# A change to a kernel

A Trainium2 kernel in raw Bass. Each change is traced through the code before it is run; then its result is given, and at the end why.

## The kernel

This version passes the check below. Parts that the changes do not touch are left out, as marked.

~~~python
from contextlib import ExitStack
import numpy as np
import concourse.bass as bass
from concourse import mybir
ALU = mybir.AluOpType
ACT = mybir.ActivationFunctionType
F32 = mybir.dt.float32
I32 = mybir.dt.int32
AX_X = mybir.AxisListType.X
P = 128
EPS = 1e-5
ALPHA = 0.2
# ... lines 13 to 15 left out
STEPS = {
    "tensor": [
        ("b_res", 1), ("b_bcast", 1), ("q_ffn2", 2), ("b_pturn", 1), ("q_scatter", 2), ("b_att", 1),
        ("m_xbc_a", 3), ("a_turn", 0), ("m_xbc_b", 3), ("m_da", 3), ("g_turn", 2), ("a_mlp1.0", 0),
        ("g_proj", 2), ("a_mlp1.1", 0), ("g_bcast", 2), ("m_cum_col", 3), ("a_fc.0", 0), ("a_fc.1", 0),
        ("a_bcast", 0), ("m_cb", 3), ("g_pturn", 2), ("q_route", 1), ("m_xrow", 3), ("g_att", 2),
        ("a_att.0", 0), ("a_att.1", 0), ("q_gather", 1), ("q_ffn1.0", 1), ("m_y.0", 3), ("m_y.1", 3),
        ("a_uturn", 0), ("q_ffn1.1", 1), ("m_yturn", 3), ("a_mlp2", 0), ("m_out", 3), ("m_turn", 2),
        ("b_proj", 0), ("m_z", 2),
    ],
    "scalar": [
        ("b_proj", 1), ("m_z", 3), ("m_dt_exp", 3), ("b_exp", 1), ("b_pturn", 1), ("b_att", 1), ("b_elu_b", 1),
        ("a_turn", 0), ("m_xbc_a", 3), ("m_xbc_b", 3), ("g_turn", 2), ("g_proj", 2), ("a_mlp1", 0),
        ("m_silu", 3), ("g_exp", 2), ("g_pturn", 2), ("a_factors", 0), ("q_route", 1), ("a_fcol", 0),
        ("m_xrow", 3), ("m_decay.0", 3), ("g_att", 2), ("a_att", 0), ("q_gather", 1), ("m_decay.1", 3),
        ("a_elu_b", 0), ("m_yturn", 3), ("q_gelu_a", 1), ("m_gated", 3), ("a_mlp2", 0), ("m_turn", 2),
        ("q_gelu_c", 1),
    ],
    "vector": [
        ("q_ffn2", 2), ("b_proj", 1), ("a_stats", 0), ("b_mask", 1), ("b_lrelu", 1), ("b_max", 1),
        ("q_scatter", 2), ("m_gate", 3), ("b_pturn", 1), ("q_x2", 2), ("g_stats", 2), ("a_norm", 0),
# ... lines 37 to 50 stand in the diff
        ("a_load", 0), ("m_spread", 3), ("a_residual", 0), ("m_store", 3),
    ],
}
def log1p_coefficients(degree):
    nodes = (1 + np.cos(np.pi * (np.arange(64) + 0.5) / 64)) / 18
    root = np.sqrt(nodes)
    return [float(c) for c in np.polynomial.polynomial.polyfit(nodes, np.arctanh(root) / root, degree)]
def gnn_ffn_mamba_kernel(nc, x, adj, mlp1_w, mlp1_b, mlp2_w, mlp2_b, W_fc, a_fc, W_hand, a_hand,
                         wr, br, w1, b1, w2, b2, gW, ga, W_in, conv_w, conv_b, dt_bias, A_log, D_skip,
                         norm_w, W_out, W_lin, b_lin, out):
    B, N, D = x.shape
    H = mlp1_w.shape[1]
    F = w1.shape[1]
    DI = W_out.shape[0]
    NH = D_skip.shape[0]
    HD = DI // NH
    DS = (conv_w.shape[0] - DI) // 2
    TAPS = conv_w.shape[1]
    U = N // P
    KD = D // P
    KH = H // P
    KF = F // P
    KI = DI // P
    KX = KI + 1
    TOPK = max(1, int(0.5 * N)) - 1
    PAD = TAPS - 1
# ... lines 77 to 80 left out
    with ExitStack() as ctx:
        def sb(name, shape, dt=F32):
            return ctx.enter_context(nc.sbuf_tensor(name, shape, dt))
# ... lines 84 to 100 left out
        w_in = sb("w_in", [P, KD, W_in.shape[1]])
        w_conv = sb("w_conv", [P, KX, TAPS])
        c_conv = sb("c_conv", [P, KX])
# ... lines 104 to 112 left out
        earlier = sb("earlier", [P, U, N])
# ... lines 114 to 173 left out
        pick = sb("pick", [P, U, P])
        pickT = sb("pickT", [P, N])
        selT = sb("selT", [P, KD, P])
        ga_ = sb("ga_", [P, KF, P])
        gsq = sb("gsq", [P, KF, P])
# ... lines 179 to 185 stand in the diff
        bT = sb("bT", [DS, N])
        cT = sb("cT", [DS, N])
        dt_raw = sb("dt_raw", [P, U * NH])
        dt_a = sb("dt_a", [P, U * NH])
        dt_e = sb("dt_e", [P, U * NH])
# ... lines 191 to 196 left out
        cumcol = sb("cumcol", [P, U, NH])
        cumB = sb("cumB", [P, NH, N])
        dec0 = sb("dec0", [P, NH, N])
        dec1 = sb("dec1", [P, NH, P])
# ... lines 201 to 215 left out
        M0, M1, M2 = bank("M0"), bank("M1"), bank("M2")
        def two(b):
            return b[:, :].rearrange("p (u n) -> p u n", u=2)
        def rows1(half, u, extra=0):
            return (A0, A1)[u][:, 0:D + extra] if half == 0 else A2[:, u * D:(u + 1) * D]
        NAMES = """a_stats a_rstd a_xn a_xT_ps a_xT  q_stats q_rstd q_xn
            g_stats g_rstd g_xn g_xT_ps g_xT  m_stats m_rstd m_xn m_xT_ps m_xT
            o1_ps o1_ready h1_ps h1_a h1_b f1_ready fb_ps top_ready gcol_ready
            arg_ready args_ready fac_ready bd_ready low_ready p1_ready y1_ps r1_ready e1_ready e1m_ready
            e1x_ready u1_ready u1T_ps z1_ready o2_ps o2_ready x1_ready
            b_h_ps b_hp b_fc b_fb_ps b_sc b_lr b_nmax b_pr b_pT_ps b_pT b_rr b_y_ps b_ea b_eb b_ec b_ue
            res_ps v1_ready
            g_h_ps g_hp g_fc g_fb_ps g_sc g_lr g_nmax g_pr g_pT_ps g_pT g_rr g_y_ps g_ea g_eb g_ue
            wsum_ready w_ps wrow_ready wcol_ready counts_ready rank_ready pick_ready sel_ps sel_ready
            up_ps ga_ready gsq_ready gpl_ready gq_ready gt_ready gl_ready yff_ps yff_ready sc_ps xs_ready
# ... lines 231 to 237 stand in the diff
        x0_loaded = sem("x0_loaded")
        cum_stored = sem("cum_stored")
        cum_spread = sem("cum_spread")
        out_stored = sem("out_stored")
# ... lines 242 to 248 stand in the diff
        a_gat_b = yg
        w_out_s = dec0[:, 0:KI, 0:D]
        w_outT = dec0[:, KI:KI + KD + 2, 0:D]
        w_lin_s = ygT[:, 0:KD, 0:D]
        a_log_s = dt_a[:, 0:NH]
        with nc.Block() as setup:
# ... lines 255 to 259 left out
            loads.append((adj_i.bitcast(I32), adj.rearrange("(u p) n -> p u n", p=P)))
# ... lines 261 to 274 left out
            loads.append((w_conv[:], conv_w.rearrange("(k p) t -> p k t", p=P)))
# ... lines 276 to 285 left out
            loads.append((c_conv[:], col(conv_b, KX)))
# ... lines 287 to 295 left out
            def _(sp):
                with nc.allow_non_contiguous_dma("parameters, once"):
                    for dst, src in loads:
                        sp.dma_start(dst, src).then_inc(LD, 16)
# ... lines 300 to 326 left out
            def _(v):
# ... lines 328 to 335 left out
                done(nc.vector.tensor_scalar(adj_f, adj_i.bitcast(I32), 0, None, ALU.is_gt))
                settle()
                done(nc.vector.tensor_scalar(mask0[:], adj_f, -1.0, NEG, ALU.add, ALU.mult))
                settle()
                done(nc.vector.tensor_reduce(rs["g"][:], adj_f, AX_X, ALU.add))
# ... lines 341 to 345 left out
                for u in range(U):
                    done(nc.vector.tensor_scalar(mask1[:, u, :], mask0[:, u, :], nmax["g"][:, u:u + 1], None, ALU.add))
# ... lines 348 to 366 left out
                    v.wait_ge(PEs, m + 1)
                    done(nc.vector.tensor_copy(w_outT[:, 2 * m:2 * m + 2, :].rearrange("p a n -> p (a n)"),
                                               (A0, A1)[m][:, :]))
                v.wait_ge(PEs, KD + 1)
                for t in range(KI):
# ... lines 372 to 378 stand in the diff
                act.wait_ge(LD, 16 * len(loads))
                nc.scalar.activation(dt_e[:, 0:NH], a_log_s, ACT.Exp).then_inc(AC, 1)
            @setup.tensor
            def _(pe):
                pe.wait_ge(LD, 16 * len(loads))
# ... lines 384 to 391 left out
                for t in range(KI):
                    for m in range(KD):
                        last = nc.tensor.matmul((M0, M1)[t // 2][:, (t % 2) * D:(t % 2 + 1) * D],
# ... lines 395 to 397 left out
        def turns(eng, name, steps):
# ... lines 399 to 401 left out
            def turn(t):
                for step, lag in order:
                    b = t - lag
                    if not (isinstance(b, int) and not 1 <= b <= B):
# ... lines 406 to 412 left out
        def parts(name, step, count):
            return {f"{name}.{i}": lambda b, i=i: step(b, i) for i in range(count)}
        def nth(b, per, i):
            return b * per - (per - i)
        def before(eng, semaphore, b):
            if not (isinstance(b, int) and b < 2):
                eng.wait_ge(semaphore, b - 1)
        block = ctx.enter_context(nc.Block())
        @block.sync
        def _(sp):
            def a_load(b):
                before(sp, S["a_xn"], b)
                sp.dma_start(x_in[:], x[b - 1].rearrange("(u p) d -> p u d", p=P)).then_inc(x_loaded, 16)
            def a_residual(b):
# ... lines 427 to 432 stand in the diff
                sp.dma_start(cumB[:], cum_dram.partition_broadcast(P)).then_inc(cum_spread, 16)
            def m_store(b):
                sp.wait_ge(S["x4_ready"], b)
                sp.dma_start(out[b - 1].rearrange("(u p) d -> p u d", p=P), x4[:]).then_inc(out_stored, 16)
            turns(sp, "sync", dict(a_load=a_load, a_residual=a_residual, m_spread=m_spread, m_store=m_store))
            sp.wait_ge(cum_stored, 16 * B)
            sp.wait_ge(out_stored, 16 * B)
        @block.gpsimd
        def _(pool):
# ... lines 442 to 444 left out
            def gate(semaphore, b, part=0):
                after(semaphore, b)
                c = GATES.setdefault((semaphore.name, part), len(GATES))
                nc.gpsimd.tensor_tensor(gate_cols[:, c:c + 1], ones[:, 0:1], ones[:, 0:1], ALU.add)
            def rstd_of(k):
                def step(b):
                    after(S[f"{k}_stats"], nth(b, 2, 2))
                    nc.gpsimd.tensor_tensor(var[k][:], mv[k][:, :, 1], epsilon[:], ALU.add).then_inc(S[f"{k}_rstd"], 1)
                    after(S[f"{k}_rstd"], nth(b, 2, 1))
                    nc.gpsimd.tensor_tensor(rstd[k][:], var[k][:], power[:], ALU.pow).then_inc(S[f"{k}_rstd"], 1)
                return step
            def a_elu_a(b):
                gate(S["e1_ready"], b)
                nc.gpsimd.tensor_scalar(e1m[:], e1[:], 1.0, None, ALU.min).then_inc(S["e1m_ready"], 1)
            def clip(k):
                def step(b):
                    gate(S[f"{k}_ea"], b)
                    nc.gpsimd.tensor_scalar(eb[k][:], ea[k][:], 1.0, None, ALU.min).then_inc(S[f"{k}_eb"], 1)
                return step
            def q_turn(b):
                if not (isinstance(b, int) and b < 2):
                    gate(S["x2_ready"], b - 1)
                after(S["q_xn"], b)
                nc.gpsimd.tensor_tensor(xs[:], x1[:], xn["q"][:], ALU.add).then_inc(S["xs_ready"], 1)
            def q_gelu_b(b):
                gate(S["gsq_ready"], b)
                nc.gpsimd.tensor_scalar(gpl[:], gsq[:], GELU_CUBE, 1.0, ALU.mult, ALU.add).then_inc(S["gpl_ready"], 1)
            def m_turn(b):
                if not (isinstance(b, int) and b < 2):
                    gate(out_stored, 16 * (b - 1))
                after(S["m_xn"], b)
                nc.gpsimd.tensor_tensor(x3b[:], x3[:], c_lin[:, None, :].to_broadcast([P, U, D]),
                                        ALU.add).then_inc(S["x3b_ready"], 1)
            def m_dt(b):
                after(S["dt_copied"], b)
                nc.gpsimd.tensor_tensor(dt_a[:], dt_raw[:], c_dt[:, :, :].rearrange("p u h -> p (u h)"),
                                        ALU.add).then_inc(S["dt_a_ready"], 1)
            CHAIN = 13
            def m_dt_log(b):
                gate(S["dt_e_ready"], b)
                w = dt_w
                links = [
                    lambda: nc.gpsimd.tensor_tensor(w[0][:], dt_e[:], twos[:], ALU.add),
# ... lines 488 to 491 left out
                    lambda: nc.gpsimd.tensor_tensor(w[5][:], w[4][:], log_c[:, 3, :], ALU.add),
                    lambda: nc.gpsimd.tensor_tensor(w[6][:], w[5][:], w[3][:], ALU.mult),
                    lambda: nc.gpsimd.tensor_tensor(w[7][:], w[6][:], log_c[:, 2, :], ALU.add),
                    lambda: nc.gpsimd.tensor_tensor(w[8][:], w[7][:], w[3][:], ALU.mult),
                    lambda: nc.gpsimd.tensor_tensor(w[9][:], w[8][:], log_c[:, 1, :], ALU.add),
                    lambda: nc.gpsimd.tensor_tensor(w[10][:], w[9][:], w[3][:], ALU.mult),
                    lambda: nc.gpsimd.tensor_tensor(w[11][:], w[10][:], log_c[:, 0, :], ALU.add),
# ... lines 499 to 501 left out
                for i, link in enumerate(links):
                    if i:
                        pool.wait_ge(S["dt_chain"], nth(b, CHAIN, i))
                    link().then_inc(S["dt_chain"], 1)
                after(S["dt_chain"], b * CHAIN)
                nc.gpsimd.tensor_tensor(dt[:, :, :].rearrange("p u h -> p (u h)"), w[12][:], dt_p[:],
                                        ALU.add).then_inc(S["dt_ready"], 1)
            def m_da(b):
# ... lines 510 to 523 stand in the diff
                nc.gpsimd.tensor_tensor(xdt[:, :, :].rearrange("p u (h d) -> p (u h) d", h=NH), heads,
                                        dt8[:, :, :].rearrange("p u h -> p (u h)")[:, :, None]
                                        .to_broadcast([P, U * NH, HD]), ALU.mult).then_inc(S["xdt_ready"], 1)
                after(S["xdt_ready"], b)
                for u in range(U):
                    last = nc.gpsimd.tensor_tensor(xr[:, u, :].rearrange("p (h d) -> p h d", h=NH),
                                                   xr[:, u, :].rearrange("p (h d) -> p h d", h=NH),
                                                   d_row[:, :, None].to_broadcast([P, NH, HD]), ALU.mult)
                last.then_inc(S["dx_ready"], 1)
            def m_rms(b):
                gate(S["ss_ready"], b)
                nc.gpsimd.tensor_scalar(ms[:], ss[:], 1.0 / DI, 4.0 * EPS, ALU.mult, ALU.add)\
                    .then_inc(S["rms_ready"], 1)
                after(S["rms_ready"], nth(b, 2, 1))
                nc.gpsimd.tensor_tensor(rms[:], ms[:], power[:], ALU.pow).then_inc(S["rms_ready"], 1)
# ... lines 539 to 545 stand in the diff
            def evac_T(k, src):
                def step(b):
                    act.wait_ge(S[f"{k}_xT_ps"], b)
                    nc.scalar.copy(xT[k][:], two(src)).then_inc(S[f"{k}_xT"], 1)
                return step
            def a_mlp1(b):
                for ps, i, m0 in ((A1, 1, 0), (A2, 2, 2)):
                    act.wait_ge(S["o1_ps"], nth(b, 2, i))
                    for m in (m0, m0 + 1):
                        last = nc.scalar.activation(o1T[:, m, :], ps[:, (m - m0) * N:(m - m0 + 1) * N], ACT.Relu,
                                                    bias=c_mlp1[:, m:m + 1])
                last.then_inc(S["o1_ready"], 1)
            def a_fcol(b):
                act.wait_ge(S["f1_ready"], b)
                for u in range(U):
                    last = nc.scalar.activation(h1[:, u, 0, 0:D], (A0, A1)[u][:, 0:D], ACT.Identity, bias=1.0)
                last.then_inc(S["h1_a"], 1)
            def a_factors(b):
                act.wait_ge(S["gcol_ready"], b)
                nc.scalar.activation(bcol[:], gcol[:], ACT.Exp)
                nc.scalar.activation(dcol[:], gcol[:], ACT.Exp, scale=ALPHA).then_inc(S["bd_ready"], 1)
                act.wait_ge(S["args_ready"], b)
                nc.scalar.activation(fac[:], args[:], ACT.Exp).then_inc(S["fac_ready"], 1)
                act.wait_ge(S["fac_ready"], b)
                act.wait_ge(S["bd_ready"], b)
                for u in range(U):
                    last = nc.scalar.activation(low[:, u, :], fac[:, 1, :], ACT.Copy, scale=dcol[:, u:u + 1])
                last.then_inc(S["low_ready"], 1)
            def a_att(b):
                act.wait_ge(S["r1_ready"], b)
                for half in range(H // D):
                    act.wait_ge(S["y1_ps"], nth(b, 2, half + 1))
                    for u in range(U):
                        last = nc.scalar.activation(e1[:, u, half * D:(half + 1) * D], rows1(half, u), ACT.Exp,
                                                    bias=-1.0, scale=r1[:, u:u + 1])
                last.then_inc(S["e1_ready"], 1)
            def a_elu_b(b):
                act.wait_ge(S["e1m_ready"], b)
                nc.scalar.activation(e1x[:], e1m[:], ACT.Exp, bias=-1.0).then_inc(S["e1x_ready"], 1)
            def a_mlp2(b):
                act.wait_ge(S["o2_ps"], b)
                for m in range(KD):
                    last = nc.scalar.activation(o2T[:, m, :], A1[:, m * N:(m + 1) * N], ACT.Relu,
                                                bias=c_mlp2[:, m:m + 1])
                last.then_inc(S["o2_ready"], 1)
            def proj(k, banks):
                def step(b):
                    act.wait_ge(S[f"{k}_fc"], b)
                    for u in range(U):
                        last = nc.scalar.activation(hp[k][:, u, :], banks[u][:, 0:D], ACT.Identity, bias=1.0)
                    last.then_inc(S[f"{k}_hp"], 1)
                return step
            def softmax(k):
                def step(b):
                    act.wait_ge(S[f"{k}_nmax"], b)
                    for u in range(U):
                        last = nc.scalar.activation(pr[k][:, u, :], lr[k][:, u, :], ACT.Exp,
                                                    bias=nmax[k][:, u:u + 1], accum_out=rs[k][:, u:u + 1])
                    last.then_inc(S[f"{k}_pr"], 1)
                return step
            def pturn(k, ps):
                def step(b):
                    act.wait_ge(S[f"{k}_pT_ps"], b)
                    nc.scalar.copy(pT[k][:], two(ps)).then_inc(S[f"{k}_pT"], 1)
                return step
            def elu_exp(k, ps):
                def step(b):
                    act.wait_ge(S[f"{k}_y_ps"], b)
                    act.wait_ge(S[f"{k}_rr"], b)
                    for u in range(U):
                        last = nc.scalar.activation(ea[k][:, u, :], two(ps)[:, u, :], ACT.Exp, bias=-1.0,
                                                    scale=rr[k][:, u:u + 1])
                    last.then_inc(S[f"{k}_ea"], 1)
                return step
            def b_elu_b(b):
                act.wait_ge(S["b_eb"], b)
                nc.scalar.activation(ec[:], eb["b"][:], ACT.Exp, bias=-1.0).then_inc(S["b_ec"], 1)
            def q_route(b):
                act.wait_ge(S["w_ps"], b)
                nc.scalar.activation(wrow[:], Q0[:, 0:N], ACT.Identity, bias=c_route[:, 0:1])\
                    .then_inc(S["wrow_ready"], 1)
            def q_gather(b):
                act.wait_ge(S["sel_ps"], b)
                nc.scalar.copy(pickT[:], Q0[:, 0:N])
                nc.scalar.copy(selT[:], Q0[:, N:].rearrange("p (k r) -> p k r", k=KD)).then_inc(S["sel_ready"], 1)
            def q_gelu_a(b):
                act.wait_ge(S["ga_ready"], b)
                nc.scalar.activation(gsq[:], ga_[:], ACT.Square).then_inc(S["gsq_ready"], 1)
# ... lines 634 to 647 stand in the diff
                act.wait_ge(S["dt_abs"], b)
                nc.scalar.activation(dt_p[:], dt_a[:], ACT.Relu)
                nc.scalar.activation(dt_e[:], dt_w[13][:], ACT.Exp, scale=-1.0).then_inc(S["dt_e_ready"], 1)
            def m_silu(b):
                act.wait_ge(S["conv"], nth(b, 3, 3))
                before(act, S["ss_ready"], b)
                nc.scalar.activation(th[:], acc[:], ACT.Tanh, scale=0.5).then_inc(S["th_ready"], 1)
            def m_z(b):
                for u in range(U):
                    act.wait_ge(S["z_ps"], nth(b, 3, u + 1))
                    last = nc.scalar.copy(dt_raw[:, u * NH:(u + 1) * NH], (M1, M0)[u][:, D:D + NH])
                    if u == U - 1:
                        last.then_inc(S["dt_copied"], 1)
                    nc.scalar.activation(tz[:, u, 0:D], (M1, M0)[u][:, 0:D], ACT.Tanh, scale=0.5)\
                        .then_inc(S["tz_ready"], 1)
                act.wait_ge(S["z_ps"], nth(b, 3, 3))
                nc.scalar.activation(tz[:, :, D:], two(M2), ACT.Tanh, scale=0.5).then_inc(S["tz_ready"], 1)
            def m_xrow(b):
                for u in range(U):
                    act.wait_ge(S["xr_ps"], nth(b, 2, u + 1))
# ... lines 668 to 676 stand in the diff
                    last = nc.scalar.activation(ysq[:, u, :], yg[:, u, :], ACT.Square, accum_out=ss[:, u:u + 1])
                last.then_inc(S["ss_ready"], 1)
            def m_yturn(b):
                for i, ps in ((1, M0), (2, M1)):
                    act.wait_ge(S["yT_ps"], nth(b, 2, i))
                    last = nc.scalar.copy(ygT[:, 2 * i - 2:2 * i, :], two(ps))
                last.then_inc(S["yT_ready"], 1)
            turns(nc.scalar, "scalar", dict(
                a_turn=evac_T("a", A0), g_turn=evac_T("g", Q0), m_turn=evac_T("m", M0),
                a_mlp1=a_mlp1, a_fcol=a_fcol, a_factors=a_factors, a_att=a_att, a_elu_b=a_elu_b, a_mlp2=a_mlp2,
                b_proj=proj("b", (A0, A2)), g_proj=proj("g", (Q0, Q1)),
                b_exp=softmax("b"), g_exp=softmax("g"), b_pturn=pturn("b", A2), g_pturn=pturn("g", Q1),
# ... lines 689 to 691 left out
                **parts("m_decay", m_decay, 2), m_xrow=m_xrow, m_gated=m_gated, m_yturn=m_yturn))
        @block.vector
        def _(v):
            def stats(k, src, ready):
                def step(b):
                    v.wait_ge(*((x_loaded, 16 * b) if ready is None else (S[ready], b)))
                    for u in range(U):
                        last = nc.vector.bn_stats(bn[k][:, u, :], src[:, u, :])
                    last.then_inc(S[f"{k}_stats"], 1)
                    v.wait_ge(S[f"{k}_stats"], nth(b, 2, 1))
# ... lines 702 to 706 left out
            def norm(k, src):
                def step(b):
                    v.wait_ge(S[f"{k}_rstd"], nth(b, 2, 2))
                    for u in range(U):
                        last = nc.vector.tensor_scalar(xn[k][:, u, :], src[:, u, :], mv[k][:, u, 0:1],
                                                       rstd[k][:, u:u + 1], ALU.subtract, ALU.mult)
                    last.then_inc(S[f"{k}_xn"], 1)
                return step
            def a_fc(b):
                v.wait_ge(S["h1_ps"], nth(b, 2, 1))
                nc.vector.tensor_scalar(h1[:, :, 1, 0:D], two(A2), 1.0, None, ALU.add).then_inc(S["h1_b"], 1)
            def a_fcol(b):
                v.wait_ge(S["h1_ps"], nth(b, 2, 2))
# ... lines 720 to 722 left out
            def a_maxima(b):
# ... lines 724 to 726 left out
                nc.vector.tensor_scalar(arg[:], A2[:, 0:N], top[:, 0:1], 1.0 - ALPHA, ALU.add, ALU.mult)\
                    .then_inc(S["arg_ready"], 1)
                nc.vector.tensor_scalar(gcol[:], f1[:, :, 1], top[:, 0:1], None, ALU.subtract)\
# ... lines 730 to 734 left out
            def a_probs(b):
# ... lines 736 to 740 left out
            def a_att(b):
                v.wait_ge(S["y1_ps"], nth(b, 2, 1))
# ... lines 743 to 745 left out
            def a_elu_c(b):
# ... lines 747 to 754 left out
            def a_uturn(b):
                for i, ps, c in ((1, A2, 0), (2, A0, 2)):
                    v.wait_ge(S["u1T_ps"], nth(b, 2, i))
                    last = nc.vector.scalar_tensor_tensor(out=z1T[:, c:c + 2, :].rearrange("p c n -> p (c n)"), in0=ps[:, :],
                                                   scalar=-1.0, in1=o1T[:, c:c + 2, :].rearrange("p c n -> p (c n)"),
                                                          op0=ALU.add, op1=ALU.add)
# ... lines 761 to 794 left out
            def elu_max(k, ps, e, ready):
                def step(b):
                    v.wait_ge(S[ready], b)
                    for u in range(U):
                        last = nc.vector.scalar_tensor_tensor(out=ue[k][:, u, :], in0=two(ps)[:, u, :],
# ... lines 800 to 803 left out
            def b_x1(b):
                v.wait_ge(S["b_ue"], b)
                v.wait_ge(S["res_ps"], b)
                nc.vector.scalar_tensor_tensor(out=v1[:, :, :].rearrange("p u d -> p (u d)"), in0=A1[:, :], scalar=-1.0,
                                               in1=ue["b"][:, :, :].rearrange("p u d -> p (u d)"), op0=ALU.add,
                                               op1=ALU.add).then_inc(S["v1_ready"], 1)
                v.wait_ge(S["v1_ready"], b)
                v.wait_ge(x0_loaded, 16 * b)
                before(v, S["xs_ready"], b)
                nc.vector.scalar_tensor_tensor(out=x1[:], in0=v1[:], scalar=0.0, in1=x0[:], op0=ALU.max, op1=ALU.add)\
                    .then_inc(S["x1_ready"], 1)
            def g_x3(b):
                v.wait_ge(S["g_ue"], b)
                before(v, S["x3b_ready"], b)
                nc.vector.scalar_tensor_tensor(out=x3[:], in0=ue["g"][:], scalar=-1.0, in1=x2[:], op0=ALU.add,
                                               op1=ALU.add).then_inc(S["x3_ready"], 1)
# ... lines 820 to 826 left out
            def q_route_col(b):
# ... lines 828 to 833 left out
            def q_rank(b):
                v.wait_ge(S["wcol_ready"], b)
                spare = gsq[:, :, :].rearrange("p (a c) r -> p a (c r)", a=4)
                for u in range(U):
                    nc.vector.tensor_scalar(spare[:, 2 * u, :], wrow[:], wcol[:, u:u + 1], None,
                                            ALU.is_gt, ALU.add, accum_out=above[:, u:u + 1])
# ... lines 840 to 845 left out
                nc.vector.tensor_tensor(rank[:], above[:], ties[:], ALU.add).then_inc(S["rank_ready"], 1)
# ... lines 847 to 850 left out
            def q_gelu_a(b):
                for i, ps, k in ((1, Q0, 0), (2, Q1, KF // 2)):
                    v.wait_ge(S["up_ps"], nth(b, 2, i))
                    last = nc.vector.tensor_tensor(ga_[:, k:k + KF // 2, :], ps[:, :].rearrange("p (k r) -> p k r", r=P),
                                                   c_up[:, k:k + KF // 2, None].to_broadcast([P, KF // 2, P]), ALU.add)
# ... lines 856 to 859 left out
            def q_ffn2(b):
                v.wait_ge(S["gt_ready"], b)
                nc.vector.scalar_tensor_tensor(out=gl[:], in0=gt[:], scalar=1.0, in1=ga_[:], op0=ALU.add, op1=ALU.mult)\
                    .then_inc(S["gl_ready"], 1)
            def q_scatter(b):
                v.wait_ge(S["yff_ps"], b)
                nc.vector.tensor_tensor(yff[:], Q0[:, 0:D], c_down[:], ALU.add).then_inc(S["yff_ready"], 1)
            def q_x2(b):
                v.wait_ge(S["sc_ps"], b)
                v.wait_ge(S["xs_ready"], b)
                for u in range(U):
                    last = nc.vector.scalar_tensor_tensor(out=x2[:, u, :], in0=two(Q1)[:, u, :], scalar=wcol[:, u:u + 1],
# ... lines 872 to 886 stand in the diff
                c = acc
                nc.vector.scalar_tensor_tensor(out=xc[:, 0:KI, :], in0=th[:, 0:KI, :], scalar=1.0, in1=c[:, 0:KI, :],
                                               op0=ALU.add, op1=ALU.mult)
                nc.vector.scalar_tensor_tensor(out=bT[:], in0=th[0:DS, KI, :], scalar=1.0, in1=c[0:DS, KI, :],
                                               op0=ALU.add, op1=ALU.mult)
                nc.vector.scalar_tensor_tensor(out=cT[:], in0=th[DS:, KI, :], scalar=1.0, in1=c[DS:, KI, :],
                                               op0=ALU.add, op1=ALU.mult).then_inc(S["xc_ready"], 1)
            def m_scan(b):
                v.wait_ge(S["dA_ps"], b)
                nc.vector.tensor_tensor_scan(cumT[0:NH, :], ones[0:NH, :], M1[0:NH, 0:N], 0.0, ALU.mult, ALU.add)\
# ... lines 897 to 904 stand in the diff
            def m_gate(b):
                for i, (cols, z) in enumerate(((tz[:, 0, 0:D], M1[:, 0:D]), (tz[:, 1, 0:D], M0[:, 0:D]),
                                               (tz[:, :, D:], two(M2)))):
                    v.wait_ge(S["tz_ready"], nth(b, 3, i + 1))
# ... lines 909 to 927 stand in the diff
                nc.vector.tensor_tensor(xr[:, u, :], (M1, M2)[u][:, :], xr[:, u, :], ALU.add)\
                    .then_inc(S["ysum"], 1)
                v.wait_ge(S["ysum"], nth(b, 2, u + 1))
                nc.vector.tensor_tensor(yg[:, u, :], xr[:, u, :], gz[:, u, :], ALU.mult)\
                    .then_inc(S["yg_ready"], 1)
            def m_out(b):
                v.wait_ge(S["out_ps"], b)
                v.wait_ge(S["rms_ready"], nth(b, 2, 2))
                v.wait_ge(S["x3b_ready"], b)
                for u in range(U):
                    last = nc.vector.scalar_tensor_tensor(out=x4[:, u, :], in0=two(M2)[:, u, :], scalar=rms[:, u:u + 1],
                                                          in1=x3b[:, u, :], op0=ALU.mult, op1=ALU.add)
                last.then_inc(S["x4_ready"], 1)
            turns(nc.vector, "vector", dict(
                a_stats=stats("a", x_in, None), q_stats=stats("q", x1, "x1_ready"),
                g_stats=stats("g", x2, "x2_ready"), m_stats=stats("m", x3, "x3_ready"),
                a_norm=norm("a", x_in), q_norm=norm("q", x1), g_norm=norm("g", x2), m_norm=norm("m", x3),
                a_fc=a_fc, a_fcol=a_fcol, a_maxima=a_maxima, a_probs=a_probs, a_att=a_att, a_elu_c=a_elu_c,
                a_uturn=a_uturn, b_proj=fcol("b", (A0, A2)), g_proj=fcol("g", (Q0, Q1)), b_mask=mask("b", A0, mask0),
                g_mask=mask("g", Q0, mask1), b_lrelu=lrelu("b"), g_lrelu=lrelu("g"),
                b_max=rowmax("b"), g_max=rowmax("g"), b_pturn=rowsum("b"),
                g_pturn=rowsum("g"), b_elu_c=elu_max("b", A2, ec, "b_ec"), g_elu_b=elu_max("g", Q1, eb["g"], "g_eb"),
                b_x1=b_x1, g_x3=g_x3, q_route=q_route, q_route_col=q_route_col, q_rank=q_rank,
# ... lines 951 to 957 stand in the diff
            def spread_column(row, column):
                return nc.tensor.transpose(row, column.to_broadcast([P, P]), ident[:])
            def turn_rows(k, ps, freed=None):
                def step(b):
                    pe.wait_ge(S[f"{k}_xn"], b)
                    if freed is not None:
                        before(pe, S[freed], b)
                    for c in range(KD):
                        for u in range(U):
                            last = nc.tensor.transpose(ps[:, c * N + u * P:c * N + (u + 1) * P],
# ... lines 968 to 970 left out
            def a_mlp1(b, i):
                pe.wait_ge(S["a_xT"], b)
                before(pe, S[("v1_ready", "b_ue")[i]], b)
                ps, m0 = ((A1, 0), (A2, 2))[i]
                for m in (m0, m0 + 1):
                    for k in range(KD):
                        last = nc.tensor.matmul(ps[:, (m - m0) * N:(m - m0 + 1) * N],
# ... lines 978 to 996 left out
            def a_att(b, half):
# ... lines 998 to 1005 left out
            def a_uturn(b):
                pe.wait_ge(S["u1_ready"], b)
                for ps, c0 in ((A2, 0), (A0, 2)):
                    for c in (c0, c0 + 1):
                        for u in range(U):
                            last = nc.tensor.transpose(ps[:, (c - c0) * N + u * P:(c - c0) * N + (u + 1) * P],
# ... lines 1012 to 1020 left out
            def proj(k, ready, src, w, banks):
                def step(b):
                    pe.wait_ge(S[ready], b)
                    for u in range(U):
                        for c in range(KD):
                            last = nc.tensor.matmul(banks[u][:, 0:D + 2], src[:, c, u * P:(u + 1) * P], w[:, c, :],
# ... lines 1027 to 1029 left out
            def bcast(k, ps):
                def step(b):
                    pe.wait_ge(S[f"{k}_hp"], b)
                    for u in range(U):
                        last = spread_column(ps[:, N + u * P:N + (u + 1) * P], fc[k][:, u, 1:2])
# ... lines 1035 to 1043 left out
            def pturn(k, ps):
                def step(b):
                    pe.wait_ge(S[f"{k}_pr"], b)
                    for j in range(U):
                        for u in range(U):
                            last = nc.tensor.transpose(ps[:, j * N + u * P:j * N + (u + 1) * P],
# ... lines 1050 to 1052 left out
            def att(k, ps):
                def step(b):
                    pe.wait_ge(S[f"{k}_pT"], b)
                    pe.wait_ge(S[f"{k}_hp"], b)
                    for u in range(U):
                        for j in range(U):
                            last = nc.tensor.matmul(ps[:, u * D:(u + 1) * D], pT[k][:, j, u * P:(u + 1) * P],
# ... lines 1060 to 1062 left out
            def q_route(b):
                pe.wait_ge(S["wsum_ready"], b)
                before(pe, S["g_sc"], b)
# ... lines 1066 to 1077 left out
            def q_ffn1(b, i):
                pe.wait_ge(S["sel_ready"], b)
                if i:
                    before(pe, S["g_ue"], b)
                ps, m0 = ((Q0, 0), (Q1, KF // 2))[i]
                for m in range(m0, m0 + KF // 2):
                    for c in range(KD):
                        last = nc.tensor.matmul(ps[:, (m - m0) * P:(m - m0 + 1) * P], w_up[:, c, m * P:(m + 1) * P],
# ... lines 1086 to 1098 left out
            def xbc_tile(ps, at, k):
                for c in range(KD):
                    last = nc.tensor.matmul(ps[:, at:at + N], w_in[:, c, X0 + k * P:X0 + (k + 1) * P], xT["m"][:, c, :],
                                            start=(c == 0), stop=(c == KD - 1))
                return last
            def m_xbc_a(b):
                pe.wait_ge(S["gz_ready"], nth(b, 3, 1))
                xbc_tile(M1, N, 4).then_inc(S["xbc_ps"], 1)
                pe.wait_ge(S["gz_ready"], nth(b, 3, 3))
                xbc_tile(M2, 0, 0)
                xbc_tile(M2, N, 1).then_inc(S["xbc_ps"], 1)
            def m_xbc_b(b):
                xbc_tile(M0, 0, 2)
                xbc_tile(M0, N, 3).then_inc(S["xbc_ps"], 1)
            def m_z(b):
                pe.wait_ge(S["m_xT"], b)
                for u in range(U):
                    for c in range(KD):
                        last = nc.tensor.matmul((M1, M0)[u][:, 0:D + NH], xT["m"][:, c, u * P:(u + 1) * P],
                                                w_in[:, c, Z0:Z0 + D + NH], start=(c == 0), stop=(c == KD - 1))
                    last.then_inc(S["z_ps"], 1)
                before(pe, S["x4_ready"], b)
                for u in range(U):
                    for c in range(KD):
                        last = nc.tensor.matmul(M2[:, u * D:(u + 1) * D], xT["m"][:, c, u * P:(u + 1) * P],
                                                w_in[:, c, Z1:Z1 + DI - D], start=(c == 0), stop=(c == KD - 1))
# ... lines 1125 to 1131 stand in the diff
            def m_cum_col(b):
                pe.wait_ge(S["cumT_ready"], b)
                for u in range(U):
                    last = nc.tensor.transpose(M1[:, u * P:(u + 1) * P], cumT[:, u * P:(u + 1) * P], ident[:])
                last.then_inc(S["cumc_ps"], 1)
            def m_cb(b):
                pe.wait_ge(S["xc_ready"], b)
                pe.wait_ge(S["cumcol_ready"], b)
                nc.tensor.matmul(M1[:, 0:N], bT[:, 0:P], cT[:, :], start=True, stop=True)
                nc.tensor.matmul(M1[:, N:N + P], bT[:, P:], cT[:, P:], start=True, stop=True).then_inc(S["cb_ps"], 1)
# ... lines 1142 to 1148 stand in the diff
                    last.then_inc(S["xr_ps"], 1)
            def m_y(b, u):
                pe.wait_ge(S["mix_ready"], nth(b, 2, u + 1))
                pe.wait_ge(S["xdt_ready"], b)
                for h in range(NH):
                    for s in range(u + 1):
                        lhsT = dec0[:, h, u * P:(u + 1) * P] if s == 0 else dec1[:, h, :]
                        last = nc.tensor.matmul((M1, M2)[u][:, h * HD:(h + 1) * HD], lhsT,
                                                xdt[:, s, h * HD:(h + 1) * HD], start=(s == 0), stop=(s == u))
                last.then_inc(S["y_ps"], 1)
            def m_yturn(b):
                pe.wait_ge(S["yg_ready"], nth(b, 2, 2))
                for ps, c0 in ((M0, 0), (M1, 2)):
                    for c in (c0, c0 + 1):
                        for u in range(U):
                            last = nc.tensor.transpose(ps[:, (c - c0) * N + u * P:(c - c0) * N + (u + 1) * P],
                                                       yg[:, u, c * P:(c + 1) * P], ident[:])
                    last.then_inc(S["yT_ps"], 1)
            def m_out(b):
                pe.wait_ge(S["yT_ready"], b)
                for u in range(U):
                    for c in range(KI):
                        last = nc.tensor.matmul(M2[:, u * D:(u + 1) * D], ygT[:, c, u * P:(u + 1) * P], w_comb[:, c, :],
                                                start=(c == 0), stop=(c == KI - 1))
                last.then_inc(S["out_ps"], 1)
            turns(nc.tensor, "tensor", dict(
                a_turn=turn_rows("a", A0, "b_sc"), g_turn=turn_rows("g", Q0),
                m_turn=turn_rows("m", M0, "yT_ready"), **parts("a_mlp1", a_mlp1, 2), **parts("a_fc", a_fc, 2),
                a_bcast=a_bcast, **parts("a_att", a_att, H // D), a_uturn=a_uturn,
                a_mlp2=a_mlp2, b_proj=proj("b", "o2_ready", o2T, w_hand, (A0, A2)),
                g_proj=proj("g", "g_xT", xT["g"], w_gat, (Q0, Q1)), b_res=b_res, b_bcast=bcast("b", A0),
                g_bcast=bcast("g", Q0), b_pturn=pturn("b", A2), g_pturn=pturn("g", Q1), b_att=att("b", A2),
                g_att=att("g", Q1), q_route=q_route, q_gather=q_gather, **parts("q_ffn1", q_ffn1, 2),
                q_ffn2=q_ffn2, q_scatter=q_scatter, m_xbc_a=m_xbc_a, m_xbc_b=m_xbc_b, m_z=m_z, m_da=m_da,
                m_cum_col=m_cum_col, m_cb=m_cb, m_xrow=m_xrow, **parts("m_y", m_y, U), m_yturn=m_yturn, m_out=m_out))
# ... lines 1184 to 1187 left out
def kernel(**inputs):
# ... lines 1189 to 1194 left out
    for name in _INS:
        a = _np.ascontiguousarray(inputs[name])
        arrays[f"in_{name}"] = a
        args.append(nc.dram_tensor(f"in_{name}", a.shape, _mybir.dt.from_np(a.dtype), kind="ExternalInput").ap())
    args.append(nc.dram_tensor("out_0", inputs["x"].shape, F32, kind="ExternalOutput").ap())
# ... lines 1200 to 1202 left out
~~~

## The check

Each version is built for the chip and then run in the instruction-level simulator with its race detector on. The run must end, and the outputs must be finite and agree with the reference within bounds. A version can fail by a data race, a semaphore race, a deadlock, NaN or inf, wrong values, a read of memory that it has not written, or a refusal by the build. The simulator fills memory that was never written with NaN and refuses most reads of bytes that still belong to an earlier tile.

## Change 1, to the kernel above

~~~diff
--- before.py
+++ after.py
@@ -37,14 +37,14 @@
         ("b_elu_c", 1), ("g_norm", 2), ("b_x1", 1), ("m_scan", 3), ("q_stats", 1), ("m_conv_b.0", 3),
         ("g_proj", 2), ("m_conv_b.1", 3), ("g_mask", 2), ("m_conv_b.2", 3), ("g_lrelu", 2), ("q_norm", 1),
         ("a_fc", 0), ("m_cum_col", 3), ("g_max", 2), ("m_silu", 3), ("a_fcol", 0), ("q_route", 1),
-        ("g_pturn", 2), ("a_maxima", 0), ("m_decay.0", 3), ("a_probs", 0), ("q_route_col", 1), ("m_cb", 3),
-        ("q_rank", 1), ("a_att", 0), ("m_decay.1", 3), ("m_mix.0", 3), ("m_mix.1", 3), ("a_elu_c", 0),
+        ("g_pturn", 2), ("a_maxima", 0), ("a_probs", 0), ("q_route_col", 1), ("m_cb", 3),
+        ("q_rank", 1), ("a_att", 0), ("m_mix.0", 3), ("m_mix.1", 3), ("a_elu_c", 0),
         ("g_elu_b", 2), ("m_y.0", 3), ("m_y.1", 3), ("a_uturn", 0), ("g_x3", 2), ("m_stats", 2),
         ("q_gelu_a", 1), ("m_norm", 2), ("q_gelu_b", 1), ("m_out", 3),
     ],
     "gpsimd": [
         ("m_dt", 3), ("a_norm", 0), ("m_dt_log", 3), ("b_elu_a", 1), ("g_norm", 2), ("m_da", 3),
-        ("m_conv_a", 3), ("q_norm", 1), ("q_turn", 1), ("m_xrow", 3), ("a_elu_a", 0), ("g_elu_a", 2),
+        ("q_norm", 1), ("q_turn", 1), ("m_xrow", 3), ("a_elu_a", 0), ("g_elu_a", 2),
         ("m_turn", 3), ("m_norm", 2), ("q_gelu_b", 1), ("m_rms", 3),
     ],
     "sync": [
@@ -179,7 +179,7 @@
         gpl = gq = gt = gl = gsq
         yff = sb("yff", [P, D])
         xs = sb("xs", [P, U, D])
-        xbc = sb("xbc", [P, KX, PAD + N])
+        bc_in = sb("bc_in", [P, PAD + N])
         acc = sb("acc", [P, KX, N])
         th = sb("th", [P, KX, N])
         xc = acc
@@ -231,7 +231,7 @@
             x2_ready x3_ready
             xbc_ps xbc_ready acc_ready conv th_ready xc_ready
             dt_copied dt_a_ready dt_abs dt_e_ready dt_chain dt_ready dA_ps cumT_ready cumc_ps cumcol_ready
-            cb_ps cb_ready z_ps tz_ready gz_ready xr_ps xr_ready xdt_ready dx_ready decarg_ready dec_ready mix_ready
+            cb_ps cb_ready z_ps tz_ready gz_ready xr_ps xr_ready xdt_ready dx_ready dec0_ready dec1_ready mix_ready
             y_ps ysum yg_ready ss_ready da_ready rms_ready yT_ps yT_ready out_ps x3b_ready x4_ready"""
         S = {name: sem(name) for name in NAMES.split()}
         x_loaded = sem("x_loaded")
@@ -242,7 +242,7 @@
         consts = sem("consts")
         setup_sem = [sem(f"setup{i}") for i in range(5)]
         DV, PL, PEs, AC, LD = setup_sem
-        adj_i = xbc[:, 0:2, 0:N]
+        adj_i = acc[:, 0:2, :]
         adj_f = th[:, 0:2, :]
         a_fc_b = e1
         a_hand_b = u1
@@ -372,7 +372,7 @@
                     done(nc.vector.tensor_scalar(w_comb[:, t, :], (M0, M1)[t // 2][:, (t % 2) * D:(t % 2 + 1) * D],
                                                  n_col[:, t:t + 1], None, ALU.mult))
                 settle()
-                nc.vector.memset(xbc[:, :, 0:PAD], 0.0).then_inc(consts, 1)
+                nc.vector.memset(bc_in[:, 0:PAD], 0.0).then_inc(consts, 1)
             DV_TURNED = 2 + 3 + U + 2 * (KH + KD + KD) + 2 + 1 + U + KD
             @setup.scalar
             def _(act):
@@ -427,6 +427,7 @@
                 before(sp, S["x1_ready"], b)
                 sp.dma_start(x0[:], x[b - 1].rearrange("(u p) d -> p u d", p=P)).then_inc(x0_loaded, 16)
             def m_spread(b):
+                before(sp, S["dec1_ready"], b)
                 sp.wait_ge(S["cumT_ready"], b)
                 sp.dma_start(cum_dram, cumT[0:NH, :]).then_inc(cum_stored, 16)
                 sp.wait_ge(cum_stored, 16 * b)
@@ -510,14 +511,6 @@
                 after(S["dt_ready"], b)
                 nc.gpsimd.tensor_tensor(dA[:], dt[:], a_row[:], ALU.mult)
                 nc.gpsimd.tensor_scalar(dt8[:], dt[:], 0.125, None, ALU.mult).then_inc(S["da_ready"], 1)
-            def m_conv_a(b):
-                for c, i in ((4, 1), (0, 2), (2, 3)):
-                    gate(S["xbc_ready"], nth(b, 3, i), i)
-                    for k in range(c, min(c + 2, KX)):
-                        last = nc.gpsimd.tensor_scalar(acc[:, k, :], xbc[:, k, PAD:PAD + N],
-                                                       w_conv[:, k, PAD:PAD + 1], c_conv[:, k:k + 1],
-                                                       ALU.mult, ALU.add)
-                last.then_inc(S["acc_ready"], 1)
             def m_xrow(b):
                 after(S["xr_ready"], b)
                 heads = xr[:, :, :].rearrange("p u (h d) -> p (u h) d", h=NH)
@@ -539,7 +532,7 @@
             turns(nc.gpsimd, "gpsimd", dict(
                 a_norm=rstd_of("a"), q_norm=rstd_of("q"), g_norm=rstd_of("g"), m_norm=rstd_of("m"),
                 a_elu_a=a_elu_a, b_elu_a=clip("b"), g_elu_a=clip("g"), q_turn=q_turn, q_gelu_b=q_gelu_b,
-                m_turn=m_turn, m_dt=m_dt, m_dt_log=m_dt_log, m_da=m_da, m_conv_a=m_conv_a, m_xrow=m_xrow,
+                m_turn=m_turn, m_dt=m_dt, m_dt_log=m_dt_log, m_da=m_da, m_xrow=m_xrow,
                 m_rms=m_rms))
         @block.scalar
         def _(act):
@@ -634,14 +627,23 @@
             def q_gelu_c(b):
                 act.wait_ge(S["gq_ready"], b)
                 nc.scalar.activation(gt[:], gq[:], ACT.Tanh, scale=GELU_SCALE).then_inc(S["gt_ready"], 1)
+            def first_tap(k, src):
+                return nc.scalar.activation(acc[:, k, :], src, ACT.Identity, bias=c_conv[:, k:k + 1],
+                                            scale=w_conv[:, k, PAD:PAD + 1])
             def m_xbc_a(b):
+                before(act, S["xc_ready"], b)
                 act.wait_ge(S["xbc_ps"], nth(b, 3, 1))
-                nc.scalar.copy(xbc[:, 4, PAD:], M1[:, N:2 * N]).then_inc(S["xbc_ready"], 1)
+                nc.scalar.copy(bc_in[:, PAD:], M1[:, N:2 * N]).then_inc(S["xbc_ready"], 1)
+                first_tap(4, M1[:, N:2 * N]).then_inc(S["acc_ready"], 1)
+                if not (isinstance(b, int) and b < 2):
+                    act.wait_ge(S["xr_ps"], nth(b, 2, 2))
                 act.wait_ge(S["xbc_ps"], nth(b, 3, 2))
-                nc.scalar.copy(xbc[:, 0:2, PAD:], two(M2)).then_inc(S["xbc_ready"], 1)
+                first_tap(0, M2[:, 0:N])
+                first_tap(1, M2[:, N:]).then_inc(S["acc_ready"], 1)
             def m_xbc_b(b):
                 act.wait_ge(S["xbc_ps"], nth(b, 3, 3))
-                nc.scalar.copy(xbc[:, 2:4, PAD:], two(M0)).then_inc(S["xbc_ready"], 1)
+                first_tap(2, M0[:, 0:N])
+                first_tap(3, M0[:, N:]).then_inc(S["acc_ready"], 1)
             def m_dt_exp(b):
                 act.wait_ge(S["dt_a_ready"], b)
                 nc.scalar.activation(dt_w[13][:], dt_a[:], ACT.Abs).then_inc(S["dt_abs"], 1)
@@ -668,9 +670,14 @@
                     last = nc.scalar.copy(xr[:, u, :], (M2, M0)[u][:, :])
                 last.then_inc(S["xr_ready"], 1)
             def m_decay(b, i):
-                act.wait_ge(S["decarg_ready"], nth(b, 2, i + 1))
-                dec = (dec0, dec1)[i]
-                nc.scalar.activation(dec[:], dec[:], ACT.Exp).then_inc(S["dec_ready"], 1)
+                act.wait_ge(S["cumcol_ready"], b)
+                act.wait_ge(cum_spread, 16 * b)
+                if not (isinstance(b, int) and b < 2):
+                    act.wait_ge(S["y_ps"], nth(b, 2, 2))
+                dec, columns = ((dec0, cumB), (dec1, cumB[:, :, P:]))[i]
+                for h in range(NH):
+                    last = nc.scalar.activation(dec[:, h, :], columns[:, h, :], ACT.Exp, bias=cumcol[:, i, h:h + 1])
+                last.then_inc(S[("dec0_ready", "dec1_ready")[i]], 1)
             def m_gated(b):
                 for u in range(U):
                     act.wait_ge(S["yg_ready"], nth(b, 2, u + 1))
@@ -872,15 +879,19 @@
                                                           in1=xs[:, u, :], op0=ALU.mult, op1=ALU.add)
                 last.then_inc(S["x2_ready"], 1)
             def m_conv_b(b, i):
-                if i == 0:
-                    v.wait_ge(S["acc_ready"], b)
-                else:
+                if i:
                     v.wait_ge(S["conv"], nth(b, 3, i))
                 tap = PAD - 1 - i
-                for k in range(KX):
-                    last = nc.vector.scalar_tensor_tensor(out=acc[:, k, :], in0=xbc[:, k, tap:tap + N],
-                                                          scalar=w_conv[:, k, tap:tap + 1], in1=acc[:, k, :],
-                                                          op0=ALU.mult, op1=ALU.add)
+                late = PAD - tap
+                for part, tiles in ((1, ((4, None),)), (2, ((0, M2[:, 0:N]), (1, M2[:, N:]))),
+                                    (3, ((2, M0[:, 0:N]), (3, M0[:, N:])))):
+                    if i == 0:
+                        v.wait_ge(S["acc_ready"], nth(b, 3, part))
+                    for k, ps in tiles:
+                        src = bc_in[:, tap + late:tap + N] if ps is None else ps[:, 0:N - late]
+                        last = nc.vector.scalar_tensor_tensor(out=acc[:, k, late:], in0=src,
+                                                              scalar=w_conv[:, k, tap:tap + 1], in1=acc[:, k, late:],
+                                                              op0=ALU.mult, op1=ALU.add)
                 last.then_inc(S["conv"], 1)
             def m_silu(b):
                 v.wait_ge(S["th_ready"], b)
@@ -897,8 +908,8 @@
                     .then_inc(S["cumT_ready"], 1)
             def m_cum_col(b):
                 v.wait_ge(S["cumc_ps"], b)
-                nc.vector.tensor_copy(cumcol[:], M1[:, 0:U * P].rearrange("p (u h) -> p u h", u=U)[:, :, 0:NH])\
-                    .then_inc(S["cumcol_ready"], 1)
+                nc.vector.tensor_scalar(cumcol[:], M1[:, 0:U * P].rearrange("p (u h) -> p u h", u=U)[:, :, 0:NH], -1.0,
+                                        None, ALU.mult).then_inc(S["cumcol_ready"], 1)
             def m_cb(b):
                 v.wait_ge(S["cb_ps"], b)
                 nc.vector.tensor_tensor(cb[:], M1[:, 0:N + P], causal[:], ALU.mult).then_inc(S["cb_ready"], 1)
@@ -909,19 +920,12 @@
                     nc.vector.scalar_tensor_tensor(out=cols, in0=cols, scalar=1.0, in1=z, op0=ALU.add,
                                                    op1=ALU.mult).then_inc(S["gz_ready"], 1)
             def m_mix(b, i):
-                v.wait_ge(S["dec_ready"], nth(b, 2, i + 1))
+                v.wait_ge(S[("dec0_ready", "dec1_ready")[i]], b)
                 v.wait_ge(S["cb_ready"], b)
                 dec, c_b = ((dec0, cb[:, None, 0:N]), (dec1, cb[:, None, N:]))[i]
-                nc.vector.tensor_tensor(dec[:], dec[:], c_b.to_broadcast([P, NH, c_b.shape[-1]]), ALU.mult)\
+                nc.vector.scalar_tensor_tensor(out=dec[:], in0=dec[:], scalar=1.0,
+                                               in1=c_b.to_broadcast([P, NH, c_b.shape[-1]]), op0=ALU.min, op1=ALU.mult)\
                     .then_inc(S["mix_ready"], 1)
-            def m_decay(b, i):
-                v.wait_ge(S["cumcol_ready"], b)
-                v.wait_ge(cum_spread, 16 * b)
-                dec, columns = ((dec0, cumB), (dec1, cumB[:, :, P:]))[i]
-                for h in range(NH):
-                    last = nc.vector.tensor_scalar(dec[:, h, :], columns[:, h, :], cumcol[:, i, h:h + 1], 0.0,
-                                                   ALU.subtract, ALU.min)
-                last.then_inc(S["decarg_ready"], 1)
             def m_y(b, u):
                 v.wait_ge(S["dx_ready"], b)
                 v.wait_ge(S["y_ps"], nth(b, 2, u + 1))
@@ -951,7 +955,7 @@
                 q_gelu_a=q_gelu_a, q_gelu_b=q_gelu_b,
                 q_ffn2=q_ffn2, q_scatter=q_scatter, q_x2=q_x2, **parts("m_conv_b", m_conv_b, PAD), m_silu=m_silu,
                 m_scan=m_scan,
-                m_cum_col=m_cum_col, m_cb=m_cb, m_gate=m_gate, **parts("m_decay", m_decay, 2),
+                m_cum_col=m_cum_col, m_cb=m_cb, m_gate=m_gate,
                 **parts("m_mix", m_mix, 2), **parts("m_y", m_y, U), m_out=m_out))
         @block.tensor
         def _(pe):
@@ -1125,7 +1129,7 @@
                 last.then_inc(S["z_ps"], 1)
             def m_da(b):
                 pe.wait_ge(S["da_ready"], b)
-                pe.wait_ge(S["xbc_ready"], nth(b, 3, 1))
+                pe.wait_ge(S["xbc_ready"], b)
                 for u in range(U):
                     last = nc.tensor.transpose(M1[0:NH, u * P:(u + 1) * P], dA[:, u, :], ident[:])
                 last.then_inc(S["dA_ps"], 1)
@@ -1142,7 +1146,6 @@
             def m_xrow(b):
                 pe.wait_ge(S["xc_ready"], b)
                 for u in range(U):
-                    pe.wait_ge(S["xbc_ready"], nth(b, 3, u + 2))
                     for c in range(KI):
                         last = nc.tensor.transpose((M2, M0)[u][:, c * P:(c + 1) * P], xc[:, c, u * P:(u + 1) * P],
                                                    ident[:])
~~~

### Trace

Step 1. The hunks in order.
- Vector step list: `m_decay.0/1` removed. Gpsimd list: `m_conv_a` removed, `m_xrow` kept.
- `xbc [P, KX, PAD+N]` becomes `bc_in [P, PAD+N]`.
- Names: `decarg_ready dec_ready` become `dec0_ready dec1_ready`.
- `adj_i` moves to `acc[:, 0:2, :]`. The setup memset moves to `bc_in[:, 0:PAD]`.
- Sync `m_spread`: new `before(sp, S["dec1_ready"], b)`.
- Gpsimd `m_conv_a` deleted, along with its entry in the dict.
- Scalar: `first_tap` added. `m_xbc_a/b` write `acc` from M1, M2, M0 and increment `acc_ready` three times. `xbc_ready` is now incremented once per b.
- Scalar `m_decay`: waits on `cumcol_ready`, `cum_spread`, `y_ps`; exp with bias `cumcol`.
- Vector `m_conv_b`: reads `bc_in`, M2, M0 and writes `acc[:, k, late:]`.
- Vector `m_cum_col` negates. `m_mix` applies min 1 and multiplies.
- Tensor `m_da` waits `xbc_ready >= b`. `m_xrow` loses its `xbc_ready` wait.

Step 2. Sizes. `two(b)` splits a bank into two halves of n. The halves `M1[:, 0:N]` and `M1[:, N:2*N]` fit one 2 KiB bank of 512 fp32, and `u=2` with U = 2 and P = 128 gives N = 256. KI = 4 from the tiles 0..3, and KX = 5.

Step 3. `adj_i` in `acc`. The DMA writes `acc[:, 0:2, :]` and `tensor_scalar(adj_f, adj_i...)` reads it into `th`. These are different buffers of 2x256 each. The main block is a later `nc.Block`, so `first_tap` overwriting `acc` comes after setup. Any other setup use of `acc` would stand in omitted lines.

Step 4. Convolution values. For i = 0, 1, 2: tap = 2, 1, 0 and late = 1, 2, 3 with PAD = 3. Output `acc[:, k, late:]` has 256-late columns. Source `ps[:, 0:256-late]` has the same count. `bc_in[:, tap+late : tap+N]` is `bc_in[:, 3:tap+256]`, length 253+tap = 256-late. Position j of the input reaches output j+late, as before; the zero pad contributed nothing. The pad columns are no longer read, so the memset is harmless.

Step 5. Operand rules. `first_tap` has PSUM input, SBUF output and [P,1] bias and scale, which ScalarE takes. `m_conv_b` has one PSUM tensor input (`ps`) and `acc` in SBUF, so the one-PSUM-input limit of VectorE holds. `m_mix` reads only SBUF.

Step 6. `acc_ready` counts. For b = 1 the increments are 1, 2, 3, and `nth(1,3,part)` waits for 1, 2, 3. For b = 2 the waits are 4, 5, 6. Each increment follows the tiles it covers on the ScalarE FIFO. For i > 0, `conv >= nth(b,3,i)` implies that the three parts arrived.

Step 7. Reuse of `acc` and `bc_in` at b = 2. `before(act, S["xc_ready"], b)` waits for 1, after all conv reads and the bT/cT reads of tile 4. Tiles 0..3 as `xc` are still read by tensor `m_xrow`; `act.wait_ge(S["xr_ps"], nth(b, 2, 2))`, however, would ask for `xr_ps`. With `nth(b,per,i) = b*per-(per-i)`, that is 2b, or 4 for b = 2. The question is whether this refers to the current batch's `m_xrow`, which itself needs `xc_ready` b.

Step 8. Following that value. PE `m_xrow` has `last.then_inc(S["xr_ps"], 1)` at the indentation of the u loop, so there are 2 increments per b, and ACT's `m_xrow` waits `nth(b, 2, u+1)`: 1 and 2 for b = 1, 3 and 4 for b = 2. `nth(2,2,2)` = 4-(2-2) = 4. The fourth increment comes from PE `m_xrow(2)`. That step waits `xc_ready >= 2`. `xc_ready` 2 comes from Vector `m_silu(2)`, which needs `th_ready`; ACT `m_silu(2)` waits `conv >= nth(2,3,3)` = 6; Vector `m_conv_b(2, 0)` waits `acc_ready >= nth(2,3,2)` = 5; that is the increment of `first_tap(1, ...)`, which stands behind the ACT wait itself.Step 9. Cross-check of step 8 against other uses. `nth(b, 3, u + 1)` in `m_z` and `nth(b, 2, i)` in `a_mlp1` name the current batch's increments. Reuse waits elsewhere subtract one: `gate(S["x2_ready"], b - 1)` and `before` with `b - 1`. The new wait has no `b - 1`. The guard skips it at b = 1 only. The circle is ACT `first_tap(0)` → Vector conv → ACT tanh → Vector `m_silu` → PE `m_xrow(2)` → ACT. Tensor cannot supply four counts from batch 1, since `m_xrow(1)` gives two. No printed line breaks it for B >= 2. B is a runtime shape, but the lag-3 pipeline with the `b - 1` guards is written for B > 1.

Step 10. Scalar `m_decay`, guarded the same way: `act.wait_ge(S["y_ps"], nth(b, 2, 2))` at b = 2 asks for 4. `m_y` increments once per call, two per b. The fourth comes from `m_y(2, 1)`, which waits `mix_ready >= 4`, from `m_mix(2, 1)`, which waits `dec1_ready >= 2`, written by this very step. This is a second independent circle. At a middle b = 3 it asks for 6, again its own batch.

Step 11. `cumB`, `cumcol`, `dec`. The DMA rewrite waits `dec1_ready >= b-1`, after both exps of the previous batch. Vector `m_cum_col(b)` follows `m_mix.1(b-1)`, which waited on `dec1_ready`. `m_mix` waits name the right buffer. These close by those lines.

Step 12. Range of exp. Before, min 0 stood ahead of Exp; now Exp takes cumB - cum[s], positive for t < s, up to 127 steps of dt·|A|. Above about 88 it gives inf, and `op0=ALU.min` brings it to 1. The inputs are not shown, so an inf on the way is only possible.

Step 13. Bank M1. `nc.scalar.copy(bc_in[:, PAD:], M1[:, N:2 * N]).then_inc(S["xbc_ready"], 1)` is followed by `first_tap(4, M1[:, N:2 * N])`, a second read of M1. Tensor `m_da` waits `da_ready` and `xbc_ready >= b`, then writes `M1[0:NH, u*P:...]`. `da_ready` comes from the Pool chain, whose ACT part `m_dt_exp` precedes `m_xbc_a`. Nothing orders the transpose after the tap's read. Columns 0..255 and 256..511 are disjoint, yet the PSUM page of the Trainium skill says a TensorE write and a ScalarE read of one bank and quadrant at once collide whatever the columns. Whether they overlap in time depends on when `da_ready` arrives.

Step 14. Removed waits in tensor `m_xrow`. `xc_ready` follows every conv read of M2 and M0, and each conv follows the ScalarE taps, so the banks are free there.

Step 15. Weighing. Two wait cycles are certain on every schedule once b = 2 is reached: `xr_ps` at 2b and `y_ps` at 2b are both fed only by work behind the waiter. The M1 overlap in batch 1 could be reported earlier as a bank conflict, and the unclipped exp is a further possibility, but both depend on timing or data. The forecast is that the run stops with ScalarE waiting at batch 2 for `xr_ps`.

Verdict before the run: it deadlocks (chance of passing: 3 in 100).

### Result

The version failed with a data race.

~~~text
PsumBankConflict: PSUM bank conflict (core 0): PE WRITE(M1) and the earlier Activation READ(M1) both use PSUM bank 6, partitions 0-31, and nothing orders them: the earlier instruction is Activation instruction #112 and engine PE is only synchronized with Activation instructions through #111.
Prior Instruction I-945 : ACT Activation out=[dt.float32@acc_set+1024:[[1280, 128], [1, 256]]] in=[dt.float32@M1_set+256:[[512, 128], [1, 256]], dt.float32@c_conv_set+4:[[5, 128], [1, 1]], dt.float32@w_conv_set+19:[[20, 128], [1, 1]], 0] func=ActivationFunctionType.Identity  update:S[acc_ready]++1
Current Instruction I-2883 :  PE Matmult wait:S[xbc_ready]>=1 out=[dt.float32@M1_set:[[512, 8], [1, 128]]] in=[dt.float32@ident_set:[[128, 128], [1, 128]], dt.float32@dA_set:[[16, 128], [1, 8]]] start_tensor_calc=True stop_tensor_calc=True is_transpose=True tile_size=(128, 32) tile_position=(0, 0) 
~~~

## Trying a fix

Step 13 found it: ACT #112 is `first_tap(4, ...)` reading `M1`; the transpose in PE `m_da` waits `xbc_ready` >= 1, signalled by the copy, #111. `acc_ready` at 3b-2 covers #112. Steps 8 and 10's own-batch waits need b-1, a deadlock that the race precedes.

~~~diff
--- before.py
+++ after.py
@@ -637,5 +637,5 @@
                 first_tap(4, M1[:, N:2 * N]).then_inc(S["acc_ready"], 1)
                 if not (isinstance(b, int) and b < 2):
-                    act.wait_ge(S["xr_ps"], nth(b, 2, 2))
+                    act.wait_ge(S["xr_ps"], nth(b - 1, 2, 2))
                 act.wait_ge(S["xbc_ps"], nth(b, 3, 2))
                 first_tap(0, M2[:, 0:N])
@@ -674,5 +674,5 @@
                 act.wait_ge(cum_spread, 16 * b)
                 if not (isinstance(b, int) and b < 2):
-                    act.wait_ge(S["y_ps"], nth(b, 2, 2))
+                    act.wait_ge(S["y_ps"], nth(b - 1, 2, 2))
                 dec, columns = ((dec0, cumB), (dec1, cumB[:, :, P:]))[i]
                 for h in range(NH):
@@ -1131,4 +1131,5 @@
                 pe.wait_ge(S["da_ready"], b)
                 pe.wait_ge(S["xbc_ready"], b)
+                pe.wait_ge(S["acc_ready"], nth(b, 3, 1))
                 for u in range(U):
                     last = nc.tensor.transpose(M1[0:NH, u * P:(u + 1) * P], dA[:, u, :], ident[:])
~~~

At b = 1 the transpose waits for `acc_ready` >= 1, the increment of the tap on `M1`; later increments follow it on ScalarE. That tap precedes the `xr_ps` wait, so no circle arises. At b = 2 both reuse waits ask for 2, supplied by batch 1. The unclipped `Exp` may give inf, which `ALU.min` turns into 1. The remaining risk is a left-out line, such as another setup use of `acc`, so a pass is likely. Chance of passing: 85 in 100.

The patched version produced NaN or inf.

~~~text
NonfiniteError: dt.float32@cumB_set:[[2048, 128], [1, 256]]_acted has 8128 nonfinite elements, 24.8046875%
~~~

### A second try, on top of the first

The first fault is gone: the run passes the `M1` conflict and shows the overflow of step 12. The message concerns the `Exp` reading one head of `cumB`, [128, 256] elements. Of these 32768, 8128 = 128 * 127 / 2 are nonfinite, the pairs with t < s for i = 0. There `cumB` minus `cumcol` is positive, and the change moved the clip at 0 behind `Exp`; `ALU.min` in `m_mix` comes after the check. The exponent must be clipped first. `Relu` of cum[s] - cum[t] followed by `Exp` with scale -1 does this on ScalarE, without restoring the Vector step. It needs `cumcol` with its own sign. The in-place `Exp` needs a wait, so `dec0_ready` and `dec1_ready` count two per batch, and their waits in `m_mix` and `m_spread` follow.

~~~diff
--- before.py
+++ after.py
@@ -428,5 +428,6 @@
                 sp.dma_start(x0[:], x[b - 1].rearrange("(u p) d -> p u d", p=P)).then_inc(x0_loaded, 16)
             def m_spread(b):
-                before(sp, S["dec1_ready"], b)
+                if not (isinstance(b, int) and b < 2):
+                    sp.wait_ge(S["dec1_ready"], nth(b - 1, 2, 2))
                 sp.wait_ge(S["cumT_ready"], b)
                 sp.dma_start(cum_dram, cumT[0:NH, :]).then_inc(cum_stored, 16)
@@ -677,6 +678,10 @@
                 dec, columns = ((dec0, cumB), (dec1, cumB[:, :, P:]))[i]
                 for h in range(NH):
-                    last = nc.scalar.activation(dec[:, h, :], columns[:, h, :], ACT.Exp, bias=cumcol[:, i, h:h + 1])
-                last.then_inc(S[("dec0_ready", "dec1_ready")[i]], 1)
+                    last = nc.scalar.activation(dec[:, h, :], columns[:, h, :], ACT.Relu, bias=cumcol[:, i, h:h + 1],
+                                                scale=-1.0)
+                ready = S[("dec0_ready", "dec1_ready")[i]]
+                last.then_inc(ready, 1)
+                act.wait_ge(ready, nth(b, 2, 1))
+                nc.scalar.activation(dec[:], dec[:], ACT.Exp, scale=-1.0).then_inc(ready, 1)
             def m_gated(b):
                 for u in range(U):
@@ -909,6 +914,6 @@
             def m_cum_col(b):
                 v.wait_ge(S["cumc_ps"], b)
-                nc.vector.tensor_scalar(cumcol[:], M1[:, 0:U * P].rearrange("p (u h) -> p u h", u=U)[:, :, 0:NH], -1.0,
-                                        None, ALU.mult).then_inc(S["cumcol_ready"], 1)
+                nc.vector.tensor_copy(cumcol[:], M1[:, 0:U * P].rearrange("p (u h) -> p u h", u=U)[:, :, 0:NH])\
+                    .then_inc(S["cumcol_ready"], 1)
             def m_cb(b):
                 v.wait_ge(S["cb_ps"], b)
@@ -921,5 +926,5 @@
                                                    op1=ALU.mult).then_inc(S["gz_ready"], 1)
             def m_mix(b, i):
-                v.wait_ge(S[("dec0_ready", "dec1_ready")[i]], b)
+                v.wait_ge(S[("dec0_ready", "dec1_ready")[i]], nth(b, 2, 2))
                 v.wait_ge(S["cb_ready"], b)
                 dec, c_b = ((dec0, cb[:, None, 0:N]), (dec1, cb[:, None, N:]))[i]
~~~

`Relu` yields at least 0, so `Exp` with scale -1 stays within 0 and 1, and t >= s keeps its value. Each decay semaphore gains 2 per batch: `Exp` waits for 2b-1, `m_mix` for 2b, and `m_spread` for 2b-2, after the last read of `cumB`. No semaphore or buffer is added. The risks are a slipped count and a further fault behind the nonfinite stop, which came before the later mixing steps had run. Chance of passing: 88 in 100.

The patched version passed the check.

The pass bears out the wait added in `m_da` and the clip before `Exp`; the patched version was not run on a chip. No run tested the two `b - 1` waits alone. `ALU.min` did not save the first try, as its forecast hoped: the check stopped at the `Exp` output. The second try speaks of `cumB` minus `cumcol`; in the version that failed `cumcol` holds the negated sum, so the positive exponent is `cumB` plus `cumcol`. The patch cures both faults. It gives up the single ScalarE pass per decay; `ALU.min` and the `xbc_ready` wait in `m_da` are now redundant.

## Why change 1 failed

The deciding rule is the Trainium skill's PSUM page: two engines on one bank and quadrant must be kept apart, whatever the columns. Before the change the copy was ScalarE's only read of tile 4 in `M1`, and it carried the increment that `m_da` waited for; the taps read `xbc` in SBUF.

The second fault falls under the check's failure by NaN or inf: the message shows that it stops at the `Exp` result, and a later `min` does not excuse the value. That `min` makes 1 of an inf, so no run shows that the overflow alone would have harmed the outputs. Before the change `ALU.subtract, ALU.min` with 0.0 on VectorE stood ahead of `Exp`, so no positive exponent reached it.

A chip would be harmed by the first fault whenever the two accesses overlap: the PSUM page reports `PSUM_COLLISION` and wrong read data. Whether they overlap in this kernel is not run.

The trace in hindsight. Step 13 had the pair, the bank and the missing order, but step 15 ranked it below the wait cycles because it depends on timing. The detector asks only whether a wait orders the two, so the conflict is certain once both instructions are reached.

Both are in batch 1, while the cycles need b = 2, where the guard `b < 2` no longer skips the wait. Ranking by batch would have put the bank conflict first. Step 9 also calls B "a runtime shape", but `B, N, D = x.shape` fixes it when the kernel is built; the cycles do not rest on that.

The cycles of steps 8 and 10 recount correctly: `nth(2, 2, 2)` is 4, and counts 3 and 4 come from work behind the waiter. That failure is not run. The patched version has neither cycle, since `nth(b - 1, 2, 2)` is 2 at b = 2.

Step 12 left inf as "only possible"; the run after the first try showed it. It spoke of up to 127 steps, but the count of 8128 equals that of all pairs with t < s, neighbours included, so in that head one step seems to have been enough to overflow.

To carry over. When a second reader of a PSUM bank is added on the same engine after the instruction that raises the release semaphore, check that the next writer waits for an increment on the last reader or on a later compute instruction or drain of that engine, by moving the increment or, as here, by a further wait. Rank an unordered bank pair in the first batch above a wait cycle that starts only in the second, where the steps concerned have the same lag. A clip that guards `Exp` belongs before it, for a check on finite values sees the result before any later `min`.
